# Pairing the first group's opening lookups: schedule, id spreading and first-pair ordering in the embedding tower kernel

A Trainium2 kernel in raw Bass, reviewed for correctness before it was run.

## The reference

~~~python
import numpy as np
import jax
import jax.numpy as jnp
def _softmax(x, axis=-1):
    return jax.nn.softmax(x, axis=axis)
def _gelu(x):
    return jax.nn.gelu(x, approximate=True)
def _silu(x):
    return jax.nn.silu(x)
def _sigmoid(x):
    return jax.nn.sigmoid(x)
def _layernorm(x, axis=-1, eps=1e-05):
    m = jnp.mean(x, axis=axis, keepdims=True)
    v = jnp.var(x, axis=axis, keepdims=True)
    return (x - m) / jnp.sqrt(v + eps)
def _scatter_add(tgt, idx, src, axis=0):
    return tgt.at[idx].add(src)
def _segment_sum(src, seg, n):
    return jax.ops.segment_sum(src, seg, n)
kernel_name = 'mk_dlrm_tower_d1_rec_r8_f699b3'
def setup_inputs(seed: int=0):
    np.random.seed(seed)
    _w = jnp.asarray
    def _rec_inputs():
        import jax
        import jax.numpy as jnp
        _tk = jax.random.key(seed)
        dense_ctx = jax.random.normal(jax.random.fold_in(_tk, 190), (2048, 16), jnp.float32)
        ids = jnp.stack([jax.random.randint(jax.random.fold_in(_tk, 200 + f), (2048,), 0, v, jnp.int32) for f, v in enumerate([125000, 12500, 12500, 1000, 12500, 1000, 12500, 1000, 1000, 12500, 1250, 1000, 12500, 1000, 1000, 1000, 1250, 12500, 1250, 12500, 12500, 1250, 1000, 1000, 1000, 1000, 1000])], axis=1)
        tbl_0 = 0.05 * jax.random.normal(jax.random.fold_in(_tk, 500 + 0), (125000, 128), jnp.float32)
        tbl_1 = 0.05 * jax.random.normal(jax.random.fold_in(_tk, 500 + 1), (12500, 128), jnp.float32)
        tbl_2 = 0.05 * jax.random.normal(jax.random.fold_in(_tk, 500 + 2), (12500, 128), jnp.float32)
        tbl_3 = 0.05 * jax.random.normal(jax.random.fold_in(_tk, 500 + 3), (1000, 128), jnp.float32)
        tbl_4 = 0.05 * jax.random.normal(jax.random.fold_in(_tk, 500 + 4), (12500, 128), jnp.float32)
        tbl_5 = 0.05 * jax.random.normal(jax.random.fold_in(_tk, 500 + 5), (1000, 128), jnp.float32)
        tbl_6 = 0.05 * jax.random.normal(jax.random.fold_in(_tk, 500 + 6), (12500, 128), jnp.float32)
        tbl_7 = 0.05 * jax.random.normal(jax.random.fold_in(_tk, 500 + 7), (1000, 128), jnp.float32)
        tbl_8 = 0.05 * jax.random.normal(jax.random.fold_in(_tk, 500 + 8), (1000, 128), jnp.float32)
        tbl_9 = 0.05 * jax.random.normal(jax.random.fold_in(_tk, 500 + 9), (12500, 128), jnp.float32)
        tbl_10 = 0.05 * jax.random.normal(jax.random.fold_in(_tk, 500 + 10), (1250, 128), jnp.float32)
        tbl_11 = 0.05 * jax.random.normal(jax.random.fold_in(_tk, 500 + 11), (1000, 128), jnp.float32)
        tbl_12 = 0.05 * jax.random.normal(jax.random.fold_in(_tk, 500 + 12), (12500, 128), jnp.float32)
        tbl_13 = 0.05 * jax.random.normal(jax.random.fold_in(_tk, 500 + 13), (1000, 128), jnp.float32)
        tbl_14 = 0.05 * jax.random.normal(jax.random.fold_in(_tk, 500 + 14), (1000, 128), jnp.float32)
        tbl_15 = 0.05 * jax.random.normal(jax.random.fold_in(_tk, 500 + 15), (1000, 128), jnp.float32)
        tbl_16 = 0.05 * jax.random.normal(jax.random.fold_in(_tk, 500 + 16), (1250, 128), jnp.float32)
        tbl_17 = 0.05 * jax.random.normal(jax.random.fold_in(_tk, 500 + 17), (12500, 128), jnp.float32)
        tbl_18 = 0.05 * jax.random.normal(jax.random.fold_in(_tk, 500 + 18), (1250, 128), jnp.float32)
        tbl_19 = 0.05 * jax.random.normal(jax.random.fold_in(_tk, 500 + 19), (12500, 128), jnp.float32)
        tbl_20 = 0.05 * jax.random.normal(jax.random.fold_in(_tk, 500 + 20), (12500, 128), jnp.float32)
        tbl_21 = 0.05 * jax.random.normal(jax.random.fold_in(_tk, 500 + 21), (1250, 128), jnp.float32)
        tbl_22 = 0.05 * jax.random.normal(jax.random.fold_in(_tk, 500 + 22), (1000, 128), jnp.float32)
        tbl_23 = 0.05 * jax.random.normal(jax.random.fold_in(_tk, 500 + 23), (1000, 128), jnp.float32)
        tbl_24 = 0.05 * jax.random.normal(jax.random.fold_in(_tk, 500 + 24), (1000, 128), jnp.float32)
        tbl_25 = 0.05 * jax.random.normal(jax.random.fold_in(_tk, 500 + 25), (1000, 128), jnp.float32)
        tbl_26 = 0.05 * jax.random.normal(jax.random.fold_in(_tk, 500 + 26), (1000, 128), jnp.float32)
        _rk = jax.random.fold_in(_tk, 7)
        W_top1 = 0.0521996 * jax.random.normal(jax.random.fold_in(_tk, 801), (367, 512), jnp.float32)
        W_top2 = 0.0441942 * jax.random.normal(jax.random.fold_in(_tk, 802), (512, 256), jnp.float32)
        W_top3 = 0.0625 * jax.random.normal(jax.random.fold_in(_tk, 803), (256, 1), jnp.float32)
        b_top1 = jnp.zeros((512,), jnp.float32)
        b_top2 = jnp.zeros((256,), jnp.float32)
        return (dense_ctx, ids, tbl_0, tbl_1, tbl_2, tbl_3, tbl_4, tbl_5, tbl_6, tbl_7, tbl_8, tbl_9, tbl_10, tbl_11, tbl_12, tbl_13, tbl_14, tbl_15, tbl_16, tbl_17, tbl_18, tbl_19, tbl_20, tbl_21, tbl_22, tbl_23, tbl_24, tbl_25, tbl_26, W_top1, b_top1, W_top2, b_top2, W_top3)
    dense_ctx, ids, tbl_0, tbl_1, tbl_2, tbl_3, tbl_4, tbl_5, tbl_6, tbl_7, tbl_8, tbl_9, tbl_10, tbl_11, tbl_12, tbl_13, tbl_14, tbl_15, tbl_16, tbl_17, tbl_18, tbl_19, tbl_20, tbl_21, tbl_22, tbl_23, tbl_24, tbl_25, tbl_26, W_top1, b_top1, W_top2, b_top2, W_top3 = _rec_inputs()
    def _L0_rec_setup():
        import jax, jax.numpy as jnp
        import numpy as np
        NUM_FEATURES = 27
        EMBED_DIM = 128
        BATCH = 4096
        key = jax.random.key(seed)
        inputs = jax.random.normal(key, (BATCH, NUM_FEATURES, EMBED_DIM), dtype=jnp.float32)
        return {'inputs': inputs}
    _L0_rec_all = _L0_rec_setup()
    _L0_rec_in = {k: v for k, v in _L0_rec_all.items() if k in ()}
    del _L0_rec_all
    return {'dense_ctx': dense_ctx, 'ids': ids, 'tbl_0': tbl_0, 'tbl_1': tbl_1, 'tbl_2': tbl_2, 'tbl_3': tbl_3, 'tbl_4': tbl_4, 'tbl_5': tbl_5, 'tbl_6': tbl_6, 'tbl_7': tbl_7, 'tbl_8': tbl_8, 'tbl_9': tbl_9, 'tbl_10': tbl_10, 'tbl_11': tbl_11, 'tbl_12': tbl_12, 'tbl_13': tbl_13, 'tbl_14': tbl_14, 'tbl_15': tbl_15, 'tbl_16': tbl_16, 'tbl_17': tbl_17, 'tbl_18': tbl_18, 'tbl_19': tbl_19, 'tbl_20': tbl_20, 'tbl_21': tbl_21, 'tbl_22': tbl_22, 'tbl_23': tbl_23, 'tbl_24': tbl_24, 'tbl_25': tbl_25, 'tbl_26': tbl_26, 'W_top1': W_top1, 'b_top1': b_top1, 'W_top2': W_top2, 'b_top2': b_top2, 'W_top3': W_top3}
def reference(dense_ctx, ids, tbl_0, tbl_1, tbl_2, tbl_3, tbl_4, tbl_5, tbl_6, tbl_7, tbl_8, tbl_9, tbl_10, tbl_11, tbl_12, tbl_13, tbl_14, tbl_15, tbl_16, tbl_17, tbl_18, tbl_19, tbl_20, tbl_21, tbl_22, tbl_23, tbl_24, tbl_25, tbl_26, W_top1, b_top1, W_top2, b_top2, W_top3):
    import jax
    import jax.numpy as jnp
    def _L0_rec_ref(inputs):
        import jax, jax.numpy as jnp
        import numpy as np
        NUM_FEATURES = 27
        EMBED_DIM = 128
        BATCH = 4096
        interactions = jnp.einsum('bnd,bmd->bnm', inputs, inputs)
        n = inputs.shape[1]
        i, j = jnp.triu_indices(n, k=1)
        return interactions[:, i, j]
    e = jnp.stack([tbl_0[ids[:, 0]], tbl_1[ids[:, 1]], tbl_2[ids[:, 2]], tbl_3[ids[:, 3]], tbl_4[ids[:, 4]], tbl_5[ids[:, 5]], tbl_6[ids[:, 6]], tbl_7[ids[:, 7]], tbl_8[ids[:, 8]], tbl_9[ids[:, 9]], tbl_10[ids[:, 10]], tbl_11[ids[:, 11]], tbl_12[ids[:, 12]], tbl_13[ids[:, 13]], tbl_14[ids[:, 14]], tbl_15[ids[:, 15]], tbl_16[ids[:, 16]], tbl_17[ids[:, 17]], tbl_18[ids[:, 18]], tbl_19[ids[:, 19]], tbl_20[ids[:, 20]], tbl_21[ids[:, 21]], tbl_22[ids[:, 22]], tbl_23[ids[:, 23]], tbl_24[ids[:, 24]], tbl_25[ids[:, 25]], tbl_26[ids[:, 26]]], axis=1)
    z = _L0_rec_ref(e)
    z = z.reshape(z.shape[0], -1)
    h = jnp.concatenate([z, dense_ctx], axis=1)
    h = jnp.maximum(h @ W_top1 + b_top1, 0.0)
    h = jnp.maximum(h @ W_top2 + b_top2, 0.0)
    y = h @ W_top3
    return y
_drawn_inputs = setup_inputs
def setup_inputs(seed=0):
    import zlib
    import numpy as np
    out = dict(_drawn_inputs(seed))
    spreads = {'b_top1': (0.0, 0.1), 'b_top2': (0.0, 0.1)}
    factors = {}
    for name, (base, spread) in spreads.items():
        noise = np.random.default_rng([zlib.crc32(name.encode()), seed]).standard_normal(out[name].shape)
        drawn = base * np.exp(spread * noise) if base else spread * noise
        out[name] = jnp.asarray(drawn.astype(out[name].dtype))
    for name, factor in factors.items():
        out[name] = (out[name] * factor).astype(out[name].dtype)
    return out
~~~

## The kernel before

This version passed the check below.

~~~python
from contextlib import ExitStack
import numpy as np
import concourse.bass as bass
from concourse import mybir
F32 = mybir.dt.float32
F32R = mybir.dt.float32r
I32 = mybir.dt.int32
ALU = mybir.AluOpType
ACT = mybir.ActivationFunctionType
P = 128
BATCH = 2048
NF = 27
DIM = 128
DENSE = 16
HID1, HID2 = 512, 256
M1, M2 = HID1 // P, HID2 // P
TILES = 2
PAIR = TILES * P
PAIRS = BATCH // PAIR
LAST = PAIRS - 1
VOCAB_ONEHOT = 1000
ROWS = 125
ROWS_PER = VOCAB_ONEHOT // ROWS
ONEHOT = [3, 5, 7, 8, 11, 13, 14, 15, 22, 23]
GATHERED = [f for f in range(NF) if f not in ONEHOT]
NG, NO = len(GATHERED), len(ONEHOT)
SLOT_FEATURE = GATHERED + ONEHOT
ONEHOT_RING = 3
SET = NO // 2
LOOKUPS = [(0, 0, 1), (1, 0, 1), (0, 1, 2), (1, 1, 1), (1, 2, 2), (0, 3, 2), (1, 4, 2), (0, 5, 2), (1, 6, 2), (0, 7, 1)]
IDS_PARTS = ((0, 3), (3, SET))
EMB_BANKS = 3
TURNS_A_BANK = 4
TURN_BANKS = -(-NG // TURNS_A_BANK)
def list_lookups():
    out, pieces = [], 0
    for group, p0, pairs in LOOKUPS:
        for k in range(group * SET, (group + 1) * SET):
            out.append((p0, k, p0, pairs, pieces))
            pieces += pairs
    return out
LOOKUP_LIST = list_lookups()
def list_banks():
    out = []
    for p in range(PAIRS):
        looks = [("look", i) for i, lookup in enumerate(LOOKUP_LIST) if lookup[0] == p]
        turns = [[("turn", p * TILES + t, n) for n in range(TURN_BANKS)] for t in range(TILES)]
        cut = len(looks) * 3 // 5
        out += looks[:cut] + turns[0] + looks[cut:] + turns[1]
    return out
BANK_LIST = list_banks()
BANK_INDEX = {bank: i for i, bank in enumerate(BANK_LIST)}
HALVES, ABREAST = 2, 2
QUARTERS = HALVES * ABREAST
GROUPS = P // QUARTERS
GRAM_COLS = ABREAST * NF
HALF_ROWS = P // HALVES
GRAM_PART = HALF_ROWS + GRAM_COLS
GROUPS_A_BANK = 8
GRAM_BANKS = 2
TILE_GRAMS = GROUPS // GROUPS_A_BANK
PAIR_GRAMS = TILES * TILE_GRAMS
RUN = TILES * GROUPS
SHIFTS = 14
FIRSTS = NF - 1
STEP_FIRSTS = (9, 9, 8)
STEPS = len(STEP_FIRSTS)
DENSE_PART = 96
MLP_CHUNKS = M1 + M2 + 1
STAGES = 4
NQ = P
QUAD = 1
DENSE_COLUMN = (STEPS - 1) * P + DENSE_PART
def product_place(first, shift):
    step = min(first // STEP_FIRSTS[0], STEPS - 1)
    place = (shift - 1) * STEP_FIRSTS[step] + first - step * STEP_FIRSTS[0]
    if step == STEPS - 1 and place >= DENSE_PART:
        place += DENSE
    return step, place
def folded_pairs():
    seen, out = set(), []
    for first in range(FIRSTS):
        for shift in range(1, SHIFTS + 1):
            row, other = divmod(first * NF + first + shift, NF)
            pair = frozenset((row, other))
            if pair in seen:
                continue
            seen.add(pair)
            step, place = product_place(first, shift)
            slot = row if place >= row else row - NF
            out.append((step * P + place - slot, slot, other))
    assert len(out) == NF * (NF - 1) // 2
    return out
def build(nc, dense_t, ids_rows, ids_onehot, gathered_tables, onehot_tables, w1, w2, w3, b1, b2, out):
    with ExitStack() as ctx:
        def sb(name, shape, dt=F32):
            return ctx.enter_context(nc.sbuf_tensor(name, shape, dt))
        def sem(name):
            return ctx.enter_context(nc.semaphore(name))
        def bank(name):
            return ctx.enter_context(nc.psum_tensor(name, [P, 512], F32))
        idx = sb("idx", [P, PAIRS, TILES * NG], I32)
        ids_b = sb("ids_b", [P, SET * TILES * PAIR], I32)
        rows = sb("rows", [P, TILES, NG, DIM])
        emb = sb("emb", [P, TILES, P, NF])
        gram = sb("gram", [P, ABREAST, NF, RUN])
        z = sb("z", [P, STEPS, PAIR])
        table_hi = sb("table_hi", [P, NO, ROWS_PER, DIM], F32R)
        table_lo = sb("table_lo", [P, NO, ROWS_PER, DIM], F32R)
        onehot = sb("onehot", [P, ONEHOT_RING, ROWS_PER * PAIR], F32R)
        row_id_i = sb("row_id_i", [P, ROWS_PER], I32)
        ident = sb("ident", [P, P])
        w1_sb = sb("w1_sb", [P, STEPS, HID1])
        w2_sb = sb("w2_sb", [P, M1, HID2])
        w3_sb = sb("w3_sb", [P, M2])
        b1_sb = sb("b1_sb", [P, M1])
        b2_sb = sb("b2_sb", [P, M2])
        dense = sb("dense", [P, 2, PAIR])
        held = sb("held", [P, SET, PAIR])
        h1 = sb("h1", [P, M1, PAIR])
        h2 = sb("h2", [P, M2, PAIR])
        y = sb("y", [1, 2, PAIR])
        products = nc.dram_tensor("products", (2, NF, NF, QUARTERS, RUN), F32)
        last_products = nc.dram_tensor("last_products", (TILES, NF, NF, QUARTERS, GROUPS), F32)
        part = ROWS_PER * DIM
        gram_flat = gram[:, :, :, :].rearrange("p s j g -> p (s j g)")
        stages = [gram_flat[0:ROWS, k * part:(k + 1) * part] for k in range(STAGES - 1)]
        stages.append(h1[0:ROWS, :, :].rearrange("p m b -> p (m b)"))
        first_ids_i = z[0:NO, 0, :].bitcast(I32)
        first_ids = z[0:NO, 1, :]
        emb_ps = [bank(f"emb_ps{i}") for i in range(EMB_BANKS)]
        gram_ps = [bank(f"gram_ps{i}") for i in range(GRAM_BANKS)]
        mlp_ps = [bank(f"mlp_ps{i}") for i in range(2)]
        row_id = bank("row_id")
        spread_ps = [ps[:, c0:c0 + PAIR] for ps in mlp_ps for c0 in (0, PAIR)]
        HALF_TABLE = part // GRAM_BANKS
        idx_loaded = [sem(f"idx_loaded{i}") for i in range(2)]
        ids_first = sem("ids_first")
        ids_first_f = sem("ids_first_f")
        ids_spread = sem("ids_spread")
        ids_loaded = [sem(f"ids_loaded{i}") for i in range(len(IDS_PARTS))]
        table_loaded = [sem(f"table_loaded{i}") for i in range(NO)]
        weights_loaded = sem("weights_loaded")
        dense_loaded = [sem(f"dense_loaded{i}") for i in range(2)]
        dense_placed = sem("dense_placed")
        held_taken = sem("held_taken")
        held_placed = sem("held_placed")
        gathered = [[sem(f"gathered{t}_{i}") for i in range(TURN_BANKS)] for t in range(TILES)]
        ident_steps = sem("ident_steps")
        table_rounded = sem("table_rounded")
        table_shown = sem("table_shown")
        table_split = sem("table_split")
        numbered = sem("numbered")
        onehot_ready = sem("onehot_ready")
        onehot_read = sem("onehot_read")
        turned = sem("turned")
        emb_taken = sem("emb_taken")
        gram_full = sem("gram_full")
        gram_taken = sem("gram_taken")
        products_out = sem("products_out")
        z_loaded = sem("z_loaded")
        last_z_loaded = [sem(f"last_z_loaded{t}") for t in range(TILES)]
        last_products_out = [sem(f"last_products_out{t}") for t in range(TILES)]
        mlp_full = sem("mlp_full")
        mlp_taken = sem("mlp_taken")
        y_stored = [sem(f"y_stored{i}") for i in range(2)]
        Z_LOADS = STEPS + 1
        ROW_PARTS = ((0, 16), (16, NF))
        TABLE_PARTS = ((0, 120), (120, ROWS))
        def turn_bank(n):
            return n * TURNS_A_BANK, min(TURNS_A_BANK, NG - n * TURNS_A_BANK)
        def turns_before(p, t, n=0):
            return (p * TILES + t) * TURN_BANKS + n
        def pieces_by(i):
            return LOOKUP_LIST[i][4] + LOOKUP_LIST[i][3]
        def tile_end(p, t):
            last = BANK_INDEX[("turn", p * TILES + t, TURN_BANKS - 1)]
            looks = [BANK_INDEX[("look", i)] for i, lookup in enumerate(LOOKUP_LIST) if lookup[0] == p]
            return max([last] + looks) + 1
        def ids_place(i):
            _, k, _, pairs, _ = LOOKUP_LIST[i]
            part = 0 if k % SET < IDS_PARTS[0][1] else 1
            first = IDS_PARTS[part][0]
            c0 = first * TILES * PAIR + (k % SET - first) * pairs * PAIR
            return part, c0, c0 + pairs * PAIR
        block = ctx.enter_context(nc.Block())
        @block.sync
        def _(sp):
            def load_ids(n, part):
                group, p0, pairs = LOOKUPS[n]
                k0, k1 = IDS_PARTS[part]
                if n > 2:
                    sp.wait_ge(onehot_ready, pieces_by((n - 1) * SET + k1 - 1))
                c0 = k0 * TILES * PAIR
                width = pairs * PAIR
                sp.dma_start(ids_b[:, c0:c0 + (k1 - k0) * width].rearrange("p (k b) -> p k b", b=width),
                             ids_onehot[group * SET + k0:group * SET + k1, p0 * PAIR:p0 * PAIR + width]
                             .partition_broadcast(P)).then_inc(ids_loaded[part], 16)
            def load_dense(p):
                if p >= 2:
                    sp.wait_ge(dense_placed, p - 1)
                sp.dma_start(dense[DENSE_PART:DENSE_PART + DENSE, p % 2, :], dense_t[:, p * PAIR:(p + 1) * PAIR]
                             ).then_inc(dense_loaded[p % 2], 16)
            def load_table(n):
                if n >= STAGES:
                    sp.wait_ge(table_split, (n - STAGES + 1) * GRAM_BANKS)
                table = onehot_tables[n].rearrange("(p j) d -> p (j d)", j=ROWS_PER)
                for p0, p1 in TABLE_PARTS:
                    sp.dma_start(stages[n % STAGES][p0:p1, :], table[p0:p1, :]).then_inc(table_loaded[n], 16)
            def store_products(p):
                sp.wait_ge(gram_taken, (p + 1) * PAIR_GRAMS)
                for q in range(QUARTERS):
                    half, s = divmod(q, ABREAST)
                    row = half * HALF_ROWS + s * NF
                    sp.dma_start(products[p % 2, :, :, q, :], gram[row:row + NF, s, :, :]).then_inc(products_out, 16)
            def entries(p, step, shift0, shift1):
                first = step * STEP_FIRSTS[0]
                offset = (p % 2) * NF * NF * PAIR + (first * (NF + 1) + shift0) * PAIR
                return bass.AP(products, offset, [[PAIR, shift1 - shift0], [(NF + 1) * PAIR, STEP_FIRSTS[step]],
                                                  [1, PAIR]])
            def store_tile(t):
                sp.wait_ge(gram_taken, LAST * PAIR_GRAMS + (t + 1) * TILE_GRAMS)
                for q in range(QUARTERS):
                    half, s = divmod(q, ABREAST)
                    row = half * HALF_ROWS + s * NF
                    for f0, f1 in ROW_PARTS:
                        sp.dma_start(last_products[t, f0:f1, :, q, :],
                                     gram[row + f0:row + f1, s, :, t * GROUPS:(t + 1) * GROUPS]
                                     ).then_inc(last_products_out[t], 16)
            def tile_entries(t, step, shift0, shift1):
                first = step * STEP_FIRSTS[0]
                offset = t * NF * NF * P + (first * (NF + 1) + shift0) * P
                return bass.AP(last_products, offset, [[P, shift1 - shift0], [(NF + 1) * P, STEP_FIRSTS[step]], [1, P]])
            def load_tile_z(t):
                sp.wait_ge(mlp_full, (LAST - 1) * MLP_CHUNKS + M1)
                sp.wait_ge(last_products_out[t], QUARTERS * len(ROW_PARTS) * 16)
                c0 = t * P
                for step in range(STEPS - 1):
                    n = STEP_FIRSTS[step] * SHIFTS
                    sp.dma_start(z[0:n, step, c0:c0 + P], tile_entries(t, step, 1, SHIFTS + 1)
                                 ).then_inc(last_z_loaded[t], 16)
                split = 1 + DENSE_PART // STEP_FIRSTS[-1]
                sp.dma_start(z[0:DENSE_PART, STEPS - 1, c0:c0 + P], tile_entries(t, STEPS - 1, 1, split)
                             ).then_inc(last_z_loaded[t], 16)
                sp.dma_start(z[DENSE_PART + DENSE:P, STEPS - 1, c0:c0 + P],
                             tile_entries(t, STEPS - 1, split, SHIFTS + 1)).then_inc(last_z_loaded[t], 16)
            def load_z(p):
                if p > 0:
                    sp.wait_ge(mlp_full, (p - 1) * MLP_CHUNKS + M1)
                sp.wait_ge(products_out, (p + 1) * QUARTERS * 16)
                for step in range(STEPS - 1):
                    n = STEP_FIRSTS[step] * SHIFTS
                    sp.dma_start(z[0:n, step, :], entries(p, step, 1, SHIFTS + 1)).then_inc(z_loaded, 16)
                split = 1 + DENSE_PART // STEP_FIRSTS[-1]
                sp.dma_start(z[0:DENSE_PART, STEPS - 1, :], entries(p, STEPS - 1, 1, split)).then_inc(z_loaded, 16)
                sp.dma_start(z[DENSE_PART + DENSE:P, STEPS - 1, :],
                             entries(p, STEPS - 1, split, SHIFTS + 1)).then_inc(z_loaded, 16)
            def store_y(p):
                sp.wait_ge(mlp_taken, (p + (2 if p == LAST else 1)) * MLP_CHUNKS)
                sp.dma_start(out[p * PAIR:(p + 1) * PAIR, :].rearrange("n o -> o n"), y[:, p % 2, :]
                             ).then_inc(y_stored[p % 2], 16)
            sp.dma_start(idx[:, 0, :], ids_rows[0, :, :]).then_inc(idx_loaded[0], 16)
            sp.dma_start(first_ids_i, ids_onehot[:, 0:PAIR]).then_inc(ids_first, 16)
            for n in range(NO):
                load_table(n)
            sp.dma_start(idx[:, 1:PAIRS, :], ids_rows[1:PAIRS, :, :].rearrange("a p f -> p a f")
                         ).then_inc(idx_loaded[1], 16)
            for dst, src in ((w1_sb, w1), (w2_sb, w2), (w3_sb, w3), (b1_sb, b1), (b2_sb, b2)):
                sp.dma_start(dst[:], src).then_inc(weights_loaded, 16)
            load_dense(0)
            load_dense(1)
            for part in range(len(IDS_PARTS)):
                load_ids(2, part)
            for p in range(PAIRS):
                if p > 0:
                    store_products(p - 1)
                    load_z(p - 1)
                    if p + 1 < PAIRS:
                        load_dense(p + 1)
                for n, lookup in enumerate(LOOKUPS):
                    if n > 2 and LOOKUPS[n - 1][1] == p:
                        for part in range(len(IDS_PARTS)):
                            load_ids(n, part)
                if 0 < p < PAIRS - 1:
                    store_y(p - 1)
            store_tile(0)
            load_tile_z(0)
            store_y(LAST - 1)
            store_tile(1)
            load_tile_z(1)
            store_y(LAST)
            for par in range(2):
                sp.wait_ge(y_stored[par], 16 * (PAIRS // 2))
        @block.gpsimd
        def _(pool):
            nc.gpsimd.memset(ident[:], 0.0).then_inc(ident_steps, 1)
            nc.gpsimd.iota(row_id_i[:], pattern=[[1, ROWS_PER]], base=0,
                           channel_multiplier=ROWS_PER).then_inc(ident_steps, 1)
            pool.wait_ge(ident_steps, 2)
            nc.gpsimd.affine_select(out=ident[:], in_=ident[:], compare_op=ALU.not_equal, fill=1.0,
                                    base=0, pattern=[[-1, P]], channel_multiplier=1).then_inc(ident_steps, 1)
            for p in range(PAIRS):
                if p < 2:
                    pool.wait_ge(idx_loaded[p], 16)
                for t in range(TILES):
                    for n in range(TURN_BANKS):
                        if p > 0:
                            pool.wait_ge(turned, turns_before(p - 1, t, n + 1))
                        first, size = turn_bank(n)
                        for f in range(first, first + size):
                            col = t * NG + f
                            pool.indirect_dma_start(
                                out=rows[:, t, f, :], out_offset=None, in_=gathered_tables[f],
                                in_offset=bass.IndirectOffsetOnAxis(ap=idx[:, p, col:col + 1], axis=0),
                            ).then_inc(gathered[t][n], 16)
        @block.tensor
        def _(pe):
            def free_emb_bank(bank):
                b = BANK_INDEX[bank]
                if b >= EMB_BANKS:
                    pe.wait_ge(emb_taken, b - EMB_BANKS + 1)
                return emb_ps[b % EMB_BANKS]
            def look_up(i):
                _, k, p0, pairs, piece = LOOKUP_LIST[i]
                ps = free_emb_bank(("look", i))
                if i < NO:
                    pe.wait_ge(table_split, (k + 1) * GRAM_BANKS)
                chunks = ROWS_PER // pairs
                width = pairs * PAIR
                for part in range(pairs):
                    pe.wait_ge(onehot_ready, piece + part + 1)
                    columns = onehot[0:ROWS, (piece + part) % ONEHOT_RING, :].rearrange("p (j b) -> p j b", b=width)
                    for c in range(chunks):
                        j = part * chunks + c
                        nc.tensor.matmul(ps[:, 0:width], table_hi[0:ROWS, k, j, :], columns[:, c, :],
                                         start=j == 0, stop=False)
                        last = nc.tensor.matmul(ps[:, 0:width], table_lo[0:ROWS, k, j, :], columns[:, c, :],
                                                start=False, stop=j == ROWS_PER - 1)
                    last.then_inc(onehot_read, 1)
            def turn(p, t):
                for n in range(TURN_BANKS):
                    ps = free_emb_bank(("turn", p * TILES + t, n))
                    first, size = turn_bank(n)
                    pe.wait_ge(gathered[t][n], (p + 1) * 16 * size)
                    for f in range(size):
                        last = nc.tensor.transpose(ps[:, f * P:(f + 1) * P], rows[:, t, first + f, :], ident[:])
                    last.then_inc(turned, 1)
            def gram_products(p, t):
                pe.wait_ge(emb_taken, tile_end(p, t))
                for i in range(TILE_GRAMS):
                    a = p * PAIR_GRAMS + t * TILE_GRAMS + i
                    if a >= GRAM_BANKS:
                        pe.wait_ge(gram_taken, a - GRAM_BANKS + 1)
                    ps = gram_ps[a % GRAM_BANKS]
                    for b in range(GROUPS_A_BANK):
                        group = i * GROUPS_A_BANK + b
                        for half in range(HALVES):
                            first = group * QUARTERS + half * ABREAST
                            samples = emb[:, t, first:first + ABREAST, :].rearrange("d s f -> d (s f)")
                            last = nc.tensor.matmul(
                                ps[half * HALF_ROWS:half * HALF_ROWS + GRAM_COLS, b * GRAM_COLS:(b + 1) * GRAM_COLS],
                                samples, samples, start=True, stop=True)
                    last.then_inc(gram_full, 1)
            def free_mlp_bank(chunk):
                if chunk >= 2:
                    pe.wait_ge(mlp_taken, chunk - 1)
                return mlp_ps[chunk % 2]
            def layer1(p, chunk, c0, c1):
                pe.wait_ge(dense_placed, p + 1)
                for m in range(M1):
                    ps = free_mlp_bank(chunk + m)
                    for s in range(STEPS):
                        k = P if s == STEPS - 1 else STEP_FIRSTS[s] * SHIFTS
                        last = nc.tensor.matmul(ps[:, 0:c1 - c0], w1_sb[0:k, s, m * P:(m + 1) * P], z[0:k, s, c0:c1],
                                                start=s == 0, stop=s == STEPS - 1)
                    last.then_inc(mlp_full, 1)
            def layer2(chunk, c0, c1):
                pe.wait_ge(mlp_taken, chunk + M1)
                for m in range(M2):
                    ps = free_mlp_bank(chunk + M1 + m)
                    for k in range(M1):
                        last = nc.tensor.matmul(ps[:, 0:c1 - c0], w2_sb[:, k, m * P:(m + 1) * P], h1[:, k, c0:c1],
                                                start=k == 0, stop=k == M1 - 1)
                    last.then_inc(mlp_full, 1)
            def layer3(chunk, c0, c1):
                pe.wait_ge(mlp_taken, chunk + M1 + M2)
                ps = free_mlp_bank(chunk + M1 + M2)
                for k in range(M2):
                    last = nc.tensor.matmul(ps[0:1, 0:c1 - c0], w3_sb[:, k:k + 1], h2[:, k, c0:c1],
                                            start=k == 0, stop=k == M2 - 1)
                last.then_inc(mlp_full, 1)
            def spread_ids(k):
                nc.tensor.matmul(spread_ps[k % len(spread_ps)][0:ROWS, :],
                                 ident[0:NO, k:k + 1].broadcast_to([NO, ROWS]), first_ids,
                                 start=True, stop=True).then_inc(ids_spread, 1)
            pe.wait_ge(ident_steps, 3)
            pe.wait_ge(ids_first_f, 1)
            for k in range(len(spread_ps)):
                spread_ids(k)
            for p in range(PAIRS):
                looks = [i for i, lookup in enumerate(LOOKUP_LIST) if lookup[0] == p]
                for i in looks:
                    if i == looks[len(looks) * 3 // 5]:
                        turn(p, 0)
                    look_up(i)
                    if i % 2 == 1 and i + len(spread_ps) <= NO + 1:
                        for k in range(i + 3, min(i + 5, NO)):
                            spread_ids(k)
                if p == LAST:
                    gram_products(p, 0)
                if p > 0:
                    if p == 1:
                        pe.wait_ge(weights_loaded, 5 * 16)
                    chunk = (p - 1) * MLP_CHUNKS
                    pe.wait_ge(z_loaded, p * Z_LOADS * 16)
                    layer1(p - 1, chunk, 0, PAIR)
                if p < LAST:
                    turn(p, 1)
                if p > 0:
                    layer2(chunk, 0, PAIR)
                if p < LAST:
                    gram_products(p, 0)
                if p > 0:
                    layer3(chunk, 0, PAIR)
                if p == LAST:
                    turn(p, 1)
                gram_products(p, 1)
            for t in range(TILES):
                chunk = (LAST + t) * MLP_CHUNKS
                pe.wait_ge(last_z_loaded[t], Z_LOADS * 16)
                layer1(LAST, chunk, t * P, (t + 1) * P)
                layer2(chunk, t * P, (t + 1) * P)
                layer3(chunk, t * P, (t + 1) * P)
        @block.vector
        def _(dve):
            def make_onehot(i, part):
                _, k, p0, pairs, piece = LOOKUP_LIST[i]
                width = pairs * PAIR
                chunks = ROWS_PER // pairs
                if i < NO:
                    dve.wait_ge(ids_spread, k // 2 * 2 + 2)
                    ids, row = spread_ps[k % len(spread_ps)][0:ROWS, :], row_id_i
                else:
                    loaded, c0, c1 = ids_place(i)
                    dve.wait_ge(ids_loaded[loaded], (i // SET - 1) * 16)
                    ids, row = ids_b[0:ROWS, c0:c1], row_id
                seq = piece + part
                if seq >= ONEHOT_RING:
                    dve.wait_ge(onehot_read, seq - ONEHOT_RING + 1)
                operands = [ids.unsqueeze(1).broadcast_to([ROWS, chunks, width]),
                            row[0:ROWS, part * chunks:(part + 1) * chunks].unsqueeze(2).broadcast_to(
                                [ROWS, chunks, width])]
                if i < NO:
                    operands.reverse()
                nc.vector.tensor_tensor(
                    onehot[0:ROWS, seq % ONEHOT_RING, :].rearrange("p (j b) -> p j b", b=width),
                    *operands, ALU.is_equal).then_inc(onehot_ready, 1)
            dve.wait_ge(ids_first, 16)
            nc.vector.tensor_copy(first_ids, first_ids_i).then_inc(ids_first_f, 1)
            dve.wait_ge(ident_steps, 2)
            nc.vector.tensor_copy(row_id[:, 0:ROWS_PER], row_id_i[:]).then_inc(numbered, 1)
            dve.wait_ge(numbered, 1)
            for n in range(NO):
                make_onehot(n, 0)
                dve.wait_ge(table_loaded[n], 16 * len(TABLE_PARTS))
                for i in range(GRAM_BANKS):
                    dve.wait_ge(table_shown, n * GRAM_BANKS + i + 1)
                    c0 = i * HALF_TABLE
                    nc.vector.tensor_tensor(
                        table_lo[0:ROWS, n, :, :].rearrange("p j d -> p (j d)")[:, c0:c0 + HALF_TABLE],
                        stages[n % STAGES][:, c0:c0 + HALF_TABLE], gram_ps[i][0:ROWS, 0:HALF_TABLE],
                        ALU.subtract).then_inc(table_split, 1)
            for i in range(NO, len(LOOKUP_LIST)):
                for part in range(LOOKUP_LIST[i][3]):
                    make_onehot(i, part)
        @block.scalar
        def _(act):
            def round_table(n):
                act.wait_ge(table_loaded[n], 16 * len(TABLE_PARTS))
                rounded = table_hi[0:ROWS, n, :, :].rearrange("p j d -> p (j d)")
                nc.scalar.copy(rounded, stages[n % STAGES]).then_inc(table_rounded, 1)
            def show_table(n):
                rounded = table_hi[0:ROWS, n, :, :].rearrange("p j d -> p (j d)")
                act.wait_ge(table_rounded, n + 1)
                for i in range(GRAM_BANKS):
                    if n > 0:
                        act.wait_ge(table_split, (n - 1) * GRAM_BANKS + i + 1)
                    c0 = i * HALF_TABLE
                    nc.scalar.copy(gram_ps[i][0:ROWS, 0:HALF_TABLE], rounded[:, c0:c0 + HALF_TABLE].bitcast(F32)
                                   ).then_inc(table_shown, 1)
            def take_lookup(i):
                _, k, _, pairs, _ = LOOKUP_LIST[i]
                act.wait_ge(onehot_read, pieces_by(i))
                ps = emb_ps[BANK_INDEX[("look", i)] % EMB_BANKS]
                if pairs == 2:
                    nc.scalar.copy(held[:, k % SET, :], ps[:, PAIR:2 * PAIR]).then_inc(held_taken, 1)
                nc.scalar.copy(emb[:, :, :, NG + k], ps[:, 0:PAIR].rearrange("d (t b) -> d t b", t=TILES)
                               ).then_inc(emb_taken, 1)
            def place_held(p):
                for n, (group, p0, pairs) in enumerate(LOOKUPS):
                    if p0 == p - 1 and pairs == 2:
                        act.wait_ge(held_taken, sum(pairs - 1 for _, _, pairs in LOOKUPS[:n + 1]) * SET)
                        slot = NG + group * SET
                        nc.scalar.copy(emb[:, :, :, slot:slot + SET].rearrange("d t b f -> d (t b) f"),
                                       held[:, :, :].rearrange("d f b -> d b f")).then_inc(held_placed, 1)
                        act.wait_ge(held_placed, sum(pairs - 1 for _, _, pairs in LOOKUPS[:n + 1]))
            def take_turned(p, t):
                for n in range(TURN_BANKS):
                    act.wait_ge(turned, turns_before(p, t, n + 1))
                    first, size = turn_bank(n)
                    ps = emb_ps[BANK_INDEX[("turn", p * TILES + t, n)] % EMB_BANKS]
                    nc.scalar.copy(emb[:, t, :, first:first + size],
                                   ps[:, 0:size * P].rearrange("d (f b) -> d b f", f=size)).then_inc(emb_taken, 1)
            def take_gram(p, t):
                if t == 0 and p > 0:
                    act.wait_ge(products_out, p * QUARTERS * 16)
                for i in range(TILE_GRAMS):
                    a = p * PAIR_GRAMS + t * TILE_GRAMS + i
                    act.wait_ge(gram_full, a + 1)
                    g0 = t * GROUPS + i * GROUPS_A_BANK
                    nc.scalar.copy(
                        gram[0:GRAM_PART, :, :, g0:g0 + GROUPS_A_BANK].rearrange("r s j g -> r (s j) g"),
                        gram_ps[a % GRAM_BANKS][0:GRAM_PART, 0:GROUPS_A_BANK * GRAM_COLS].rearrange(
                            "r (g c) -> r c g", c=GRAM_COLS)).then_inc(gram_taken, 1)
            def take_layer1(chunk, c0, c1):
                for m in range(M1):
                    act.wait_ge(mlp_full, chunk + m + 1)
                    nc.scalar.activation(h1[:, m, c0:c1], mlp_ps[(chunk + m) % 2][:, 0:c1 - c0], ACT.Relu,
                                         bias=b1_sb[:, m:m + 1]).then_inc(mlp_taken, 1)
            def take_layer2(chunk, c0, c1):
                for m in range(M2):
                    act.wait_ge(mlp_full, chunk + M1 + m + 1)
                    nc.scalar.activation(h2[:, m, c0:c1], mlp_ps[(chunk + M1 + m) % 2][:, 0:c1 - c0], ACT.Relu,
                                         bias=b2_sb[:, m:m + 1]).then_inc(mlp_taken, 1)
            def take_layer3(p, chunk, c0, c1):
                act.wait_ge(mlp_full, chunk + MLP_CHUNKS)
                if p >= 2:
                    act.wait_ge(y_stored[p % 2], p // 2 * 16)
                nc.scalar.copy(y[:, p % 2, c0:c1].rearrange("o (g q) -> o q g", q=QUARTERS),
                               mlp_ps[(chunk + M1 + M2) % 2][0:1, 0:c1 - c0].rearrange("o (q g) -> o q g", q=QUARTERS)
                               ).then_inc(mlp_taken, 1)
            def place_dense(p):
                act.wait_ge(dense_loaded[p % 2], (p // 2 + 1) * 16)
                spans = [(0, PAIR)] if p < LAST else [(t * P, (t + 1) * P) for t in range(TILES)]
                for c0, c1 in spans:
                    last = nc.scalar.copy(
                        z[DENSE_PART:DENSE_PART + DENSE, STEPS - 1, c0:c1].rearrange("d (q g) -> d q g", q=QUARTERS),
                        dense[DENSE_PART:DENSE_PART + DENSE, p % 2, c0:c1].rearrange("d (g q) -> d q g", q=QUARTERS))
                last.then_inc(dense_placed, 1)
            ahead = EMB_BANKS + 1
            for n in range(ahead):
                round_table(n)
                if n < 2:
                    show_table(n)
            for p in range(PAIRS):
                place_held(p)
                looks = [i for i, lookup in enumerate(LOOKUP_LIST) if lookup[0] == p]
                for i in looks:
                    if i == looks[len(looks) * 3 // 5]:
                        take_turned(p, 0)
                    take_lookup(i)
                    if i + 2 < NO:
                        show_table(i + 2)
                    if i + ahead < NO:
                        round_table(i + ahead)
                if p == LAST:
                    take_gram(p, 0)
                chunk = (p - 1) * MLP_CHUNKS
                if p > 0:
                    take_layer1(chunk, 0, PAIR)
                place_dense(p)
                if p < LAST:
                    take_turned(p, 1)
                if p > 0:
                    take_layer2(chunk, 0, PAIR)
                if p == 0:
                    act.wait_ge(table_split, NO * GRAM_BANKS)
                if p < LAST:
                    take_gram(p, 0)
                if p > 0:
                    take_layer3(p - 1, chunk, 0, PAIR)
                if p == LAST:
                    take_turned(p, 1)
                take_gram(p, 1)
            for t in range(TILES):
                chunk = (LAST + t) * MLP_CHUNKS
                take_layer1(chunk, t * P, (t + 1) * P)
                take_layer2(chunk, t * P, (t + 1) * P)
                take_layer3(LAST, chunk, t * P, (t + 1) * P)
def layer1_layout(w):
    laid = np.zeros((STEPS, P, HID1), w.dtype)
    for c, row, other in folded_pairs():
        i, j = sorted((SLOT_FEATURE[row], SLOT_FEATURE[other]))
        n = i * NF - i * (i + 1) // 2 + (j - i - 1)
        laid[c // NQ, (c % NQ) * QUAD + row] = w[n]
    q = DENSE_COLUMN % NQ
    laid[DENSE_COLUMN // NQ, q * QUAD:q * QUAD + DENSE] = w[NF * (NF - 1) // 2:]
    return laid.transpose(1, 0, 2)
def kernel(**inputs):
    import concourse.bacc as bacc
    from concourse.bass_utils import run_bass_kernel_spmd
    a = {k: np.asarray(v) for k, v in inputs.items()}
    ids = a["ids"]
    nc = bacc.Bacc("TRN2", target_bir_lowering=False, num_devices=1)
    arrays = {}
    def dram(name, array):
        arrays[name] = np.ascontiguousarray(array)
        return nc.dram_tensor(name, arrays[name].shape, mybir.dt.from_np(arrays[name].dtype),
                              kind="ExternalInput").ap()
    out = nc.dram_tensor("out", (BATCH, 1), F32, kind="ExternalOutput").ap()
    build(
        nc,
        dram("dense_t", a["dense_ctx"].T),
        dram("ids_rows", ids[:, GATHERED].reshape(PAIRS, TILES, P, NG).transpose(0, 2, 1, 3)
             .reshape(PAIRS, P, TILES * NG)),
        dram("ids_onehot", ids[:, ONEHOT].T),
        [dram(f"tbl_{f}_rows", a[f"tbl_{f}"]) for f in GATHERED],
        [dram(f"tbl_{f}_rows", a[f"tbl_{f}"]) for f in ONEHOT],
        dram("w1", layer1_layout(a["W_top1"])),
        dram("w2", a["W_top2"].reshape(M1, P, HID2).transpose(1, 0, 2)),
        dram("w3", a["W_top3"].reshape(M2, P).T),
        dram("b1", a["b_top1"].reshape(M1, P).T),
        dram("b2", a["b_top2"].reshape(M2, P).T),
        out,
    )
    r = run_bass_kernel_spmd(nc, [arrays], core_ids=[0])
    return r.results[0]["out"]
~~~

## The change

The change makes the first one-hot group's opening lookup cover two sample pairs, so the schedule drops from ten lookup rounds to nine and every pair after the first does five lookups. The ids of the first two pairs are loaded together into the idle `h2` and converted into two steps of `z`. They are spread over the partitions through whole `mlp_ps` banks, one bank per feature, each refilled one lookup at a time. In the first pair the second tile's transposes move ahead of the last lookup, so that PE has work while the last table is being split.

~~~diff
--- before.py
+++ after.py
@@ -26,9 +26,9 @@
 NG, NO = len(GATHERED), len(ONEHOT)
 SLOT_FEATURE = GATHERED + ONEHOT
 ONEHOT_RING = 3
 SET = NO // 2
-LOOKUPS = [(0, 0, 1), (1, 0, 1), (0, 1, 2), (1, 1, 1), (1, 2, 2), (0, 3, 2), (1, 4, 2), (0, 5, 2), (1, 6, 2), (0, 7, 1)]
+LOOKUPS = [(0, 0, 2), (1, 0, 1), (1, 1, 2), (0, 2, 2), (1, 3, 2), (0, 4, 2), (1, 5, 2), (0, 6, 2), (1, 7, 1)]
 IDS_PARTS = ((0, 3), (3, SET))
 EMB_BANKS = 3
 TURNS_A_BANK = 4
 TURN_BANKS = -(-NG // TURNS_A_BANK)
@@ -45,9 +45,10 @@
     for p in range(PAIRS):
         looks = [("look", i) for i, lookup in enumerate(LOOKUP_LIST) if lookup[0] == p]
         turns = [[("turn", p * TILES + t, n) for n in range(TURN_BANKS)] for t in range(TILES)]
         cut = len(looks) * 3 // 5
-        out += looks[:cut] + turns[0] + looks[cut:] + turns[1]
+        end = len(looks) - 1 if p == 0 else len(looks)
+        out += looks[:cut] + turns[0] + looks[cut:end] + turns[1] + looks[end:]
     return out
 BANK_LIST = list_banks()
 BANK_INDEX = {bank: i for i, bank in enumerate(BANK_LIST)}
 HALVES, ABREAST = 2, 2
@@ -125,15 +126,15 @@
         part = ROWS_PER * DIM
         gram_flat = gram[:, :, :, :].rearrange("p s j g -> p (s j g)")
         stages = [gram_flat[0:ROWS, k * part:(k + 1) * part] for k in range(STAGES - 1)]
         stages.append(h1[0:ROWS, :, :].rearrange("p m b -> p (m b)"))
-        first_ids_i = z[0:NO, 0, :].bitcast(I32)
-        first_ids = z[0:NO, 1, :]
+        first_ids_i = h2[0:NO, :, :].rearrange("k p b -> k (p b)").bitcast(I32)
+        first_ids = z[0:NO, 0:2, :].rearrange("k p b -> k (p b)")
         emb_ps = [bank(f"emb_ps{i}") for i in range(EMB_BANKS)]
         gram_ps = [bank(f"gram_ps{i}") for i in range(GRAM_BANKS)]
         mlp_ps = [bank(f"mlp_ps{i}") for i in range(2)]
         row_id = bank("row_id")
-        spread_ps = [ps[:, c0:c0 + PAIR] for ps in mlp_ps for c0 in (0, PAIR)]
+        spread_ps = mlp_ps
         HALF_TABLE = part // GRAM_BANKS
         idx_loaded = [sem(f"idx_loaded{i}") for i in range(2)]
         ids_first = sem("ids_first")
         ids_first_f = sem("ids_first_f")
@@ -259,9 +260,9 @@
                 sp.wait_ge(mlp_taken, (p + (2 if p == LAST else 1)) * MLP_CHUNKS)
                 sp.dma_start(out[p * PAIR:(p + 1) * PAIR, :].rearrange("n o -> o n"), y[:, p % 2, :]
                              ).then_inc(y_stored[p % 2], 16)
             sp.dma_start(idx[:, 0, :], ids_rows[0, :, :]).then_inc(idx_loaded[0], 16)
-            sp.dma_start(first_ids_i, ids_onehot[:, 0:PAIR]).then_inc(ids_first, 16)
+            sp.dma_start(first_ids_i, ids_onehot[:, 0:2 * PAIR]).then_inc(ids_first, 16)
             for n in range(NO):
                 load_table(n)
             sp.dma_start(idx[:, 1:PAIRS, :], ids_rows[1:PAIRS, :, :].rearrange("a p f -> p a f")
                          ).then_inc(idx_loaded[1], 16)
@@ -389,10 +390,11 @@
                     last = nc.tensor.matmul(ps[0:1, 0:c1 - c0], w3_sb[:, k:k + 1], h2[:, k, c0:c1],
                                             start=k == 0, stop=k == M2 - 1)
                 last.then_inc(mlp_full, 1)
             def spread_ids(k):
-                nc.tensor.matmul(spread_ps[k % len(spread_ps)][0:ROWS, :],
-                                 ident[0:NO, k:k + 1].broadcast_to([NO, ROWS]), first_ids,
+                width = LOOKUP_LIST[k][3] * PAIR
+                nc.tensor.matmul(spread_ps[k % len(spread_ps)][0:ROWS, 0:width],
+                                 ident[0:NO, k:k + 1].broadcast_to([NO, ROWS]), first_ids[:, 0:width],
                                  start=True, stop=True).then_inc(ids_spread, 1)
             pe.wait_ge(ident_steps, 3)
             pe.wait_ge(ids_first_f, 1)
             for k in range(len(spread_ps)):
@@ -401,21 +403,22 @@
                 looks = [i for i, lookup in enumerate(LOOKUP_LIST) if lookup[0] == p]
                 for i in looks:
                     if i == looks[len(looks) * 3 // 5]:
                         turn(p, 0)
+                    if p == 0 and i == looks[-1]:
+                        turn(p, 1)
                     look_up(i)
-                    if i % 2 == 1 and i + len(spread_ps) <= NO + 1:
-                        for k in range(i + 3, min(i + 5, NO)):
-                            spread_ids(k)
+                    if i + len(spread_ps) < NO:
+                        spread_ids(i + len(spread_ps))
                 if p == LAST:
                     gram_products(p, 0)
                 if p > 0:
                     if p == 1:
                         pe.wait_ge(weights_loaded, 5 * 16)
                     chunk = (p - 1) * MLP_CHUNKS
                     pe.wait_ge(z_loaded, p * Z_LOADS * 16)
                     layer1(p - 1, chunk, 0, PAIR)
-                if p < LAST:
+                if 0 < p < LAST:
                     turn(p, 1)
                 if p > 0:
                     layer2(chunk, 0, PAIR)
                 if p < LAST:
@@ -437,10 +440,10 @@
                 _, k, p0, pairs, piece = LOOKUP_LIST[i]
                 width = pairs * PAIR
                 chunks = ROWS_PER // pairs
                 if i < NO:
-                    dve.wait_ge(ids_spread, k // 2 * 2 + 2)
-                    ids, row = spread_ps[k % len(spread_ps)][0:ROWS, :], row_id_i
+                    dve.wait_ge(ids_spread, k + 1)
+                    ids, row = spread_ps[k % len(spread_ps)][0:ROWS, 0:width], row_id_i
                 else:
                     loaded, c0, c1 = ids_place(i)
                     dve.wait_ge(ids_loaded[loaded], (i // SET - 1) * 16)
                     ids, row = ids_b[0:ROWS, c0:c1], row_id
@@ -557,8 +560,10 @@
                 looks = [i for i, lookup in enumerate(LOOKUP_LIST) if lookup[0] == p]
                 for i in looks:
                     if i == looks[len(looks) * 3 // 5]:
                         take_turned(p, 0)
+                    if p == 0 and i == looks[-1]:
+                        take_turned(p, 1)
                     take_lookup(i)
                     if i + 2 < NO:
                         show_table(i + 2)
                     if i + ahead < NO:
@@ -568,9 +573,9 @@
                 chunk = (p - 1) * MLP_CHUNKS
                 if p > 0:
                     take_layer1(chunk, 0, PAIR)
                 place_dense(p)
-                if p < LAST:
+                if 0 < p < LAST:
                     take_turned(p, 1)
                 if p > 0:
                     take_layer2(chunk, 0, PAIR)
                 if p == 0:
~~~

## The check

The check is the build for the chip, then a run in the instruction-level simulator with its race detector on. The run must end, and the outputs must be finite and agree with the reference within bounds. The ways it can end:

A. it passes
B. a data race: two accesses to the same memory (SBUF, PSUM or DRAM) that nothing orders, a PSUM bank conflict among them
C. a semaphore race: a wait that different increments can meet, or an increment or clear that is not ordered with a wait and can change what the wait sees
D. deadlock or hang: instructions wait on each other for ever, whether the build finds the cycle, the simulator stops, or the run times out
E. NaN or inf turns up in an output or on the way
F. wrong values: finite, but they differ from the reference by more than the check allows
G. a read of memory that was never written or still holds another tile's data, or an access out of bounds
H. the build refuses the kernel: no space, an operand or instruction that the hardware rules do not allow, or a check of the builder such as low-precision accumulation
I. the chip stops the program with an error

## The review, before the run

**Schedule.** Group 0 covers pairs 0-1, 2-3, 4-5 and 6-7. Group 1 covers 0, 1-2, 3-4, 5-6 and 7. Every pair gets each group once, either directly or through `held`. In `LOOKUP_LIST`, i = 0..4 now have `pairs` = 2 and pieces 0, 2, 4, 6, 8. Lookups 5..9 have one piece each, 10..14, and i = 10 starts at piece 15.

**onehot / onehot_ready (least trusted).** `look_up(i)` on PE walks `for part in range(pairs)` and waits `onehot_ready, piece + part + 1`. The vector engine's opening loop still reads `for n in range(NO): make_onehot(n, 0)`. That was complete when the first ten lookups had one piece each. Now part 1 of lookups 0..4 is never produced, and the later loop over parts starts at i = 10.

- DVE makes (0,0), seq 0, in slot 0; `onehot_ready` = 1. It splits table 0, then makes (1,0), seq 2, in slot 2; `onehot_ready` = 2.
- PE `look_up(0)` part 0 reads slot 0. Part 1 waits for 2, which lookup 1's piece satisfies, and reads slot 1, which nothing has written. Those bytes are the simulator's NaN fill. `onehot_read` becomes 2.
- PE issues `spread_ids(2)`; `ids_spread` = 3. DVE makes (2,0), seq 4, in slot 1; `onehot_ready` = 3.
- PE `look_up(1)` part 0 waits for 3, passes and reads slot 2. Part 1 waits for 4.
- DVE's fourth piece is (3,0). It waits `ids_spread, k + 1` = 4, but `spread_ids(3)` follows `look_up(1)` on PE. It also waits `onehot_read` >= 6 - 3 + 1 = 4, while PE has given 3.

PE and DVE therefore wait on each other for ever. ACT stops in `take_lookup(1)`, which wants `onehot_read` >= 4. SP stops when it needs table splits or gram results that never come. No later increment breaks the cycle. The unwritten slot is read just before it, so a simulator that rejects non-finite operands on the way would report that first.

**spread_ps.** The banks are now whole, so 512 fp32 columns fill exactly one 2 KiB bank, the limit the Trainium skill's PSUM page sets for one matmul. `spread_ids(i + 2)` reuses the bank read by `make_onehot(i, ·)` and follows the `onehot_ready` waits of `look_up(i)`. With both parts produced, this order would be sound. As run up to the stall, each read of a bank precedes its rewrite.

**first_ids_i in h2.** SP writes it and DVE reads it after `ids_first`. ACT's first layer-2 write comes after PE's `mlp_full`, itself after `ids_first_f`. Safe. `h1` is the table stage; `h2` is not.

**first_ids in z[0:10, 0:2].** It is written by DVE and read by PE. `load_z(0)` overwrites it only after `products_out`, hence after `gram_full`, hence after all spreads. `place_dense(0)` touches partitions 96..111 of step 2 only. Safe. Ids below 1000 are exact in fp32.

**First-pair order.** `BANK_LIST` has looks 0..5, turn 0, looks 6..8, turn 1, look 9. PE and ACT both insert the second turn before `looks[-1]`, and both guard the old call with `0 < p < LAST`. Bank indices and `emb_taken` counts agree. `tile_end(0, t)` is 20 for both tiles.

**held.** Each pair from 1 to 7 places exactly one held set. `held_taken` and `held_placed` thresholds follow the new sums, and ACT waits for the placement before refilling. Safe.

**ids_b.** Lookup round n = 2 still starts at i = 10, so `(i // SET - 1) * 16` still matches. Reload triggers fall at p = 1..6 as needed.

**Build.** The 2D rearranged views are contiguous, the DMA is [10, 512] on both sides, and the matmul shapes are legal.

Chances: A 1, B 1, C 1, D 42, E 30, F 1, G 22, H 1, I 1.
Forecast: D

## The result

The version read memory that it had not written, or went out of bounds.

~~~text
RuntimeError: Attempt to read data for sbuf tensor onehot (id: 14) accessed memory that's uninitialized
~~~

## The repair

A later version passed the same check. Against the failing version:

~~~diff
--- before.py
+++ after.py
@@ -473,6 +473,8 @@
                         table_lo[0:ROWS, n, :, :].rearrange("p j d -> p (j d)")[:, c0:c0 + HALF_TABLE],
                         stages[n % STAGES][:, c0:c0 + HALF_TABLE], gram_ps[i][0:ROWS, 0:HALF_TABLE],
                         ALU.subtract).then_inc(table_split, 1)
+                for part in range(1, LOOKUP_LIST[n][3]):
+                    make_onehot(n, part)
             for i in range(NO, len(LOOKUP_LIST)):
                 for part in range(LOOKUP_LIST[i][3]):
                     make_onehot(i, part)
~~~

## Why

**The fault.** The schedule change makes `LOOKUPS[0]` equal to `(0, 0, 2)`, so lookups 0 to 4 now have two pieces each. Their pieces start at 0, 2, 4, 6 and 8. PE follows the new count with `for part in range(pairs)`. The vector engine's opening loop, which the change leaves alone, still has only `make_onehot(n, 0)`. Before the change the first ten lookups had one piece each, so that line was complete. Afterwards part 1 of lookups 0 to 4 has no producer, because the later loop over parts starts at `NO`.

**How the message comes about.** A piece lives in slot `seq % ONEHOT_RING`, with a ring of 3.

- DVE at n = 0 makes piece 0 in slot 0, and `onehot_ready` becomes 1. It then splits table 0.
- DVE at n = 1 makes lookup 1's part 0, which is piece 2, in slot 2. `onehot_ready` becomes 2.
- PE in `look_up(0)`, part 0, waits for 1 and reads slot 0.
- PE in part 1 executes `pe.wait_ge(onehot_ready, piece + part + 1)` with the value 2. Piece 2 has satisfied it. PE then reads slot 1, where piece 1 should be.

No timing avoids this. The only early writer of slot 1 is piece 4, lookup 2's part 0. On DVE it waits for `ids_spread` of 3, and the third increment comes from `spread_ids(2)`, which PE issues after `look_up(0)`. It also waits for `onehot_read` of 2, which PE gives at the end of that same part 1. Slot 1 is therefore unwritten at the first read in every order, and the tool reports `sbuf tensor onehot (id: 14)` as uninitialized.

**What lay behind it.** By the code, the run would next have hung. DVE's (3, 0) comes after (2, 0), and PE's `spread_ids(3)` comes after `look_up(1)`. DVE at (3, 0) waits for `ids_spread` of 4, while PE inside `look_up(1)`, part 1, waits for `onehot_ready` of 4, which only (3, 0) could give. The simulator stopped before that point, so the hang is not run.

**The repair.** Two added lines remove the fault:

`for part in range(1, LOOKUP_LIST[n][3]):`
`make_onehot(n, part)`

They stand after the split of table n and before the next trip's part 0. DVE now makes the pieces in the order 0, 1, 2 and so on, so the count in `onehot_ready` again means that exactly those pieces are ready. For n = 5 to 9 the added loop is empty. This is a cure: the missing data is now computed, and the same lines also give the increments whose absence would have caused the hang. They also keep the order that protects the spread banks, since `look_up(i)` cannot finish until every part of lookup i has been made from the ids bank that `spread_ids(i + 2)` refills.

The whole-bank `spread_ps`, the ids in `h2` and `z`, the moved transposes, `BANK_LIST` and the `held` schedule needed no repair. They stand unchanged in the version that passed.

**Not settled.** The message names the tensor only, not the slot, engine or instruction; those come from the trace above. Whether making part 1 before the table split would also pass is not run.

## On a chip

Yes. By the code, PE would multiply the table by whatever bytes slot 1 of `onehot` held, and then PE and DVE would wait on each other for ever, since the missing semaphore increments are missing on a chip too. The Trainium skill's page on debugging hangs lists unsatisfiable semaphore waits as a cause of kernel hangs; no chip run is shown.

## The review in hindsight

The review found the cause and chose another letter. It quoted `for n in range(NO): make_onehot(n, 0)`, counted the missing pieces, and wrote that part 1 "waits for 2, which lookup 1's piece satisfies, and reads slot 1, which nothing has written".

The step that went wrong is the ranking. The review said "The unwritten slot is read just before it, so a simulator that rejects non-finite operands on the way would report that first", and still forecast D at 42, with E at 30 and G at 22. Its text named a rejection of non-finite operands as the way the early read could be reported first; a direct report of unwritten memory had only the 22. Its own trace already put that read ahead of the stall, and a read of never-written memory is named under G.

What the review did not spell out is why the read could not be avoided. That was in the code: piece 4, the next user of slot 1, waits both for `spread_ids(2)`, issued after `look_up(0)`, and for `onehot_read` of 2, given by the very part that reads the slot. With that closed, the first failure is the read, whatever follows.

Its other findings, on the spread banks, `h2`, `held`, the bank order and `ids_b`, are not contradicted: the repair touches none of them and that version passed.

## What to carry to other kernels

When a schedule table gives an item more pieces than before, look for every producer loop that still makes a fixed piece, such as a literal `0`, and compare its number of pieces with the consumer's loop. A counting semaphore shows how many pieces were made, not which ones, so a later piece can release the wait for one that was never made and let a ring slot be read unwritten. When one missing producer causes both an early bad read and a later stall, put the events in the order that each engine's program and the waits between engines force: the run above ended at the read.
